# Delta-attention phase: how far ahead each batch's projection and operand preparation is scheduled

A Trainium2 kernel in raw Bass, reviewed for correctness before it was run.

## The reference

~~~python
import numpy as np
import jax
import jax.numpy as jnp
def _softmax(x, axis=-1):
    return jax.nn.softmax(x, axis=axis)
def _gelu(x):
    return jax.nn.gelu(x, approximate=True)
def _silu(x):
    return jax.nn.silu(x)
def _sigmoid(x):
    return jax.nn.sigmoid(x)
def _layernorm(x, axis=-1, eps=1e-05):
    m = jnp.mean(x, axis=axis, keepdims=True)
    v = jnp.var(x, axis=axis, keepdims=True)
    return (x - m) / jnp.sqrt(v + eps)
def _scatter_add(tgt, idx, src, axis=0):
    return tgt.at[idx].add(src)
def _segment_sum(src, seg, n):
    return jax.ops.segment_sum(src, seg, n)
kernel_name = 'mk_hybrid_d1_jaxref_r8_268060'
def setup_inputs(seed: int=0):
    np.random.seed(seed)
    _w = jnp.asarray
    def _L0_attn_a_setup():
        import jax, jax.numpy as jnp
        import numpy as np
        B, S = (2, 256)
        HIDDEN, MLP = (128, 256)
        N_STATE, DT_RANK, CONV_K = (16, 64, 4)
        def _causal_depthwise_conv(u, conv_w, conv_b):
            u_pad = jnp.pad(u, ((0, 0), (CONV_K - 1, 0), (0, 0)))
            seq = u.shape[1]
            y = sum((u_pad[:, k:k + seq, :] * conv_w[:, k] for k in range(CONV_K)))
            return y + conv_b
        def _selective_scan(u, A_log, x_proj_w, dt_proj_w, dt_proj_b, D_skip):
            xp = u @ x_proj_w
            delta = jax.nn.softplus(xp[..., :DT_RANK] @ dt_proj_w + dt_proj_b)
            Bm = xp[..., DT_RANK:DT_RANK + N_STATE]
            Cm = xp[..., DT_RANK + N_STATE:]
            A = -jnp.exp(A_log)
            dA = jnp.exp(delta[..., None] * A)
            dBu = delta[..., None] * Bm[:, :, None, :] * u[..., None]
            def step(h, inp):
                dA_t, dBu_t, C_t = inp
                h = dA_t * h + dBu_t
                y = jnp.einsum('bdn,bn->bd', h, C_t)
                return (h, y)
            h0 = jnp.zeros((u.shape[0], u.shape[2], N_STATE), u.dtype)
            _, ys = jax.lax.scan(step, h0, (dA.transpose(1, 0, 2, 3), dBu.transpose(1, 0, 2, 3), Cm.transpose(1, 0, 2)))
            return ys.transpose(1, 0, 2) + u * D_skip
        key = jax.random.key(seed)
        ks = jax.random.split(key, 14)
        s = 0.02
        return {'x': jax.random.normal(ks[0], (B, S, HIDDEN), jnp.float32), 'W1': jax.random.normal(ks[1], (HIDDEN, MLP), jnp.float32) * s, 'b1': jnp.zeros((MLP,), jnp.float32), 'W2': jax.random.normal(ks[2], (HIDDEN, MLP), jnp.float32) * s, 'b2': jnp.zeros((MLP,), jnp.float32), 'conv_w': jax.random.normal(ks[3], (MLP, CONV_K), jnp.float32) * s, 'conv_b': jnp.zeros((MLP,), jnp.float32), 'A_log': jnp.log(jnp.broadcast_to(jnp.arange(1, N_STATE + 1, dtype=jnp.float32), (MLP, N_STATE))), 'x_proj_w': jax.random.normal(ks[4], (MLP, DT_RANK + 2 * N_STATE), jnp.float32) * s, 'dt_proj_w': jax.random.normal(ks[5], (DT_RANK, MLP), jnp.float32) * s, 'dt_proj_b': jnp.full((MLP,), -4.0, jnp.float32), 'D_skip': jnp.ones((MLP,), jnp.float32), 'Wo': jax.random.normal(ks[6], (MLP, HIDDEN), jnp.float32) * s, 'bo': jnp.zeros((HIDDEN,), jnp.float32)}
    _L0_attn_a_in = _L0_attn_a_setup()
    def _L0_attn_b_setup():
        import jax, jax.numpy as jnp
        import numpy as np
        HID = 128
        NH = 16
        HD = HID // NH
        RD = int(HD * 0.25)
        B = 2
        S = 256
        ROPE_BASE = 10000.0
        def _rotary_tables(seq_len):
            inv_freq = 1.0 / ROPE_BASE ** (jnp.arange(0, RD, 2, dtype=jnp.float32) / RD)
            t = jnp.arange(seq_len, dtype=jnp.float32)
            freqs = jnp.outer(t, inv_freq)
            emb = jnp.concatenate([freqs, freqs], axis=-1)
            return (jnp.cos(emb)[None, None], jnp.sin(emb)[None, None])
        def _rotate_half(x):
            x1, x2 = jnp.split(x, 2, axis=-1)
            return jnp.concatenate([-x2, x1], axis=-1)
        key = jax.random.key(seed)
        ks = jax.random.split(key, 4)
        hidden_states = jax.random.normal(ks[0], (B, S, HID), jnp.float32)
        Wqkv = jax.random.normal(ks[1], (3 * HID, HID), jnp.float32) * HID ** (-0.5)
        bqkv = jnp.zeros((3 * HID,), jnp.float32)
        Wd = jax.random.normal(ks[2], (HID, HID), jnp.float32) * HID ** (-0.5)
        bd = jnp.zeros((HID,), jnp.float32)
        return {'hidden_states': hidden_states, 'Wqkv': Wqkv, 'bqkv': bqkv, 'Wd': Wd, 'bd': bd}
    _L0_attn_b_in = _L0_attn_b_setup()
    def _L0_ffn_setup():
        import jax, jax.numpy as jnp
        import numpy as np
        B, S, H, NH, E, F = (4, 128, 128, 16, 8, 512)
        D = H // NH
        EPS = 1e-05
        def _layernorm(x, g, b):
            mu = jnp.mean(x, axis=-1, keepdims=True)
            var = jnp.var(x, axis=-1, keepdims=True)
            return (x - mu) * jax.lax.rsqrt(var + EPS) * g + b
        key = jax.random.key(seed)
        ks = jax.random.split(key, 16)
        s = 0.02
        return {'x': jax.random.normal(ks[0], (B, S, H), jnp.float32), 'ln1_g': jnp.ones((H,), jnp.float32), 'ln1_b': jnp.zeros((H,), jnp.float32), 'ln2_g': jnp.ones((H,), jnp.float32), 'ln2_b': jnp.zeros((H,), jnp.float32), 'wq': jax.random.normal(ks[1], (H, H), jnp.float32) * s, 'bq': jnp.zeros((H,), jnp.float32), 'wk': jax.random.normal(ks[2], (H, H), jnp.float32) * s, 'bk': jnp.zeros((H,), jnp.float32), 'wv': jax.random.normal(ks[3], (H, H), jnp.float32) * s, 'bv': jnp.zeros((H,), jnp.float32), 'wo': jax.random.normal(ks[4], (H, H), jnp.float32) * s, 'bo': jnp.zeros((H,), jnp.float32), 'gate_w': jax.random.normal(ks[5], (H, E), jnp.float32) * s, 'gate_b': jnp.zeros((E,), jnp.float32), 'w1': jax.random.normal(ks[6], (E, H, F), jnp.float32) * s, 'b1': jnp.zeros((E, F), jnp.float32), 'w2': jax.random.normal(ks[7], (E, F, H), jnp.float32) * s, 'b2': jnp.zeros((E, H), jnp.float32)}
    _L0_ffn_in = _L0_ffn_setup()
    _d = {'L0_attn_a_x': _L0_attn_a_in['x'], 'L0_attn_a_W1': _L0_attn_a_in['W1'], 'L0_attn_a_b1': _L0_attn_a_in['b1'], 'L0_attn_a_W2': _L0_attn_a_in['W2'], 'L0_attn_a_b2': _L0_attn_a_in['b2'], 'L0_attn_a_conv_w': _L0_attn_a_in['conv_w'], 'L0_attn_a_conv_b': _L0_attn_a_in['conv_b'], 'L0_attn_a_A_log': _L0_attn_a_in['A_log'], 'L0_attn_a_x_proj_w': _L0_attn_a_in['x_proj_w'], 'L0_attn_a_dt_proj_w': _L0_attn_a_in['dt_proj_w'], 'L0_attn_a_dt_proj_b': _L0_attn_a_in['dt_proj_b'], 'L0_attn_a_D_skip': _L0_attn_a_in['D_skip'], 'L0_attn_a_Wo': _L0_attn_a_in['Wo'], 'L0_attn_a_bo': _L0_attn_a_in['bo'], 'L0_attn_b_Wqkv': _L0_attn_b_in['Wqkv'], 'L0_attn_b_bqkv': _L0_attn_b_in['bqkv'], 'L0_attn_b_Wd': _L0_attn_b_in['Wd'], 'L0_attn_b_bd': _L0_attn_b_in['bd'], 'L0_ffn_ln1_g': _L0_ffn_in['ln1_g'], 'L0_ffn_ln1_b': _L0_ffn_in['ln1_b'], 'L0_ffn_ln2_g': _L0_ffn_in['ln2_g'], 'L0_ffn_ln2_b': _L0_ffn_in['ln2_b'], 'L0_ffn_wq': _L0_ffn_in['wq'], 'L0_ffn_bq': _L0_ffn_in['bq'], 'L0_ffn_wk': _L0_ffn_in['wk'], 'L0_ffn_bk': _L0_ffn_in['bk'], 'L0_ffn_wv': _L0_ffn_in['wv'], 'L0_ffn_bv': _L0_ffn_in['bv'], 'L0_ffn_wo': _L0_ffn_in['wo'], 'L0_ffn_bo': _L0_ffn_in['bo'], 'L0_ffn_gate_w': _L0_ffn_in['gate_w'], 'L0_ffn_gate_b': _L0_ffn_in['gate_b'], 'L0_ffn_w1': _L0_ffn_in['w1'], 'L0_ffn_b1': _L0_ffn_in['b1'], 'L0_ffn_w2': _L0_ffn_in['w2'], 'L0_ffn_b2': _L0_ffn_in['b2']}
    _x0 = _d['L0_attn_a_x']
    _d['L0_attn_a_x'] = jax.random.normal(jax.random.fold_in(jax.random.key(seed), 1), (4, 512, 128), dtype=_x0.dtype)
    del _x0
    return _d
def reference(L0_attn_a_x, L0_attn_a_W1, L0_attn_a_b1, L0_attn_a_W2, L0_attn_a_b2, L0_attn_a_conv_w, L0_attn_a_conv_b, L0_attn_a_A_log, L0_attn_a_x_proj_w, L0_attn_a_dt_proj_w, L0_attn_a_dt_proj_b, L0_attn_a_D_skip, L0_attn_a_Wo, L0_attn_a_bo, L0_attn_b_Wqkv, L0_attn_b_bqkv, L0_attn_b_Wd, L0_attn_b_bd, L0_ffn_ln1_g, L0_ffn_ln1_b, L0_ffn_ln2_g, L0_ffn_ln2_b, L0_ffn_wq, L0_ffn_bq, L0_ffn_wk, L0_ffn_bk, L0_ffn_wv, L0_ffn_bv, L0_ffn_wo, L0_ffn_bo, L0_ffn_gate_w, L0_ffn_gate_b, L0_ffn_w1, L0_ffn_b1, L0_ffn_w2, L0_ffn_b2):
    def _L0_attn_a_ref(x, W1, b1, W2, b2, conv_w, conv_b, A_log, x_proj_w, dt_proj_w, dt_proj_b, D_skip, Wo, bo):
        import jax, jax.numpy as jnp
        import numpy as np
        B, S = (2, 256)
        HIDDEN, MLP = (128, 256)
        N_STATE, DT_RANK, CONV_K = (16, 64, 4)
        def _causal_depthwise_conv(u, conv_w, conv_b):
            u_pad = jnp.pad(u, ((0, 0), (CONV_K - 1, 0), (0, 0)))
            seq = u.shape[1]
            y = sum((u_pad[:, k:k + seq, :] * conv_w[:, k] for k in range(CONV_K)))
            return y + conv_b
        def _selective_scan(u, A_log, x_proj_w, dt_proj_w, dt_proj_b, D_skip):
            xp = u @ x_proj_w
            delta = jax.nn.softplus(xp[..., :DT_RANK] @ dt_proj_w + dt_proj_b)
            Bm = xp[..., DT_RANK:DT_RANK + N_STATE]
            Cm = xp[..., DT_RANK + N_STATE:]
            A = -jnp.exp(A_log)
            dA = jnp.exp(delta[..., None] * A)
            dBu = delta[..., None] * Bm[:, :, None, :] * u[..., None]
            def step(h, inp):
                dA_t, dBu_t, C_t = inp
                h = dA_t * h + dBu_t
                y = jnp.einsum('bdn,bn->bd', h, C_t)
                return (h, y)
            h0 = jnp.zeros((u.shape[0], u.shape[2], N_STATE), u.dtype)
            _, ys = jax.lax.scan(step, h0, (dA.transpose(1, 0, 2, 3), dBu.transpose(1, 0, 2, 3), Cm.transpose(1, 0, 2)))
            return ys.transpose(1, 0, 2) + u * D_skip
        gate = jax.nn.sigmoid(x @ W2 + b2)
        u = x @ W1 + b1
        u = jax.nn.sigmoid(_causal_depthwise_conv(u, conv_w, conv_b))
        y = _selective_scan(u, A_log, x_proj_w, dt_proj_w, dt_proj_b, D_skip)
        return y * gate @ Wo + bo
    def _L0_attn_b_ref(hidden_states, Wqkv, bqkv, Wd, bd):
        import jax, jax.numpy as jnp
        import numpy as np
        HID = 128
        NH = 16
        HD = HID // NH
        RD = int(HD * 0.25)
        B = 2
        S = 256
        ROPE_BASE = 10000.0
        def _rotary_tables(seq_len):
            inv_freq = 1.0 / ROPE_BASE ** (jnp.arange(0, RD, 2, dtype=jnp.float32) / RD)
            t = jnp.arange(seq_len, dtype=jnp.float32)
            freqs = jnp.outer(t, inv_freq)
            emb = jnp.concatenate([freqs, freqs], axis=-1)
            return (jnp.cos(emb)[None, None], jnp.sin(emb)[None, None])
        def _rotate_half(x):
            x1, x2 = jnp.split(x, 2, axis=-1)
            return jnp.concatenate([-x2, x1], axis=-1)
        b, s, _ = hidden_states.shape
        qkv = hidden_states @ Wqkv.T + bqkv
        qkv = qkv.reshape(b, s, 3, NH, HD).transpose(2, 0, 3, 1, 4)
        q, k, v = (qkv[0], qkv[1], qkv[2])
        cos, sin = _rotary_tables(s)
        q_rot, q_pass = (q[..., :RD], q[..., RD:])
        k_rot, k_pass = (k[..., :RD], k[..., RD:])
        q_rot = q_rot * cos + _rotate_half(q_rot) * sin
        k_rot = k_rot * cos + _rotate_half(k_rot) * sin
        q = jnp.concatenate([q_rot, q_pass], axis=-1)
        k = jnp.concatenate([k_rot, k_pass], axis=-1)
        scale = HD ** (-0.5)
        logits = jnp.einsum('bhqd,bhkd->bhqk', q, k) * scale
        causal_mask = jnp.triu(jnp.full((s, s), -jnp.inf, dtype=logits.dtype), 1)
        probs = jax.nn.softmax(logits + causal_mask, axis=-1)
        L = jnp.eye(s, dtype=probs.dtype) - jnp.tril(probs, -1)
        rhs = jnp.diagonal(probs, axis1=-2, axis2=-1)[..., None] * v
        A = jax.scipy.linalg.solve_triangular(L, rhs, lower=True)
        attn_output = A.transpose(0, 2, 1, 3).reshape(b, s, HID)
        return attn_output @ Wd.T + bd
    def _L0_ffn_ref(x, ln1_g, ln1_b, ln2_g, ln2_b, wq, bq, wk, bk, wv, bv, wo, bo, gate_w, gate_b, w1, b1, w2, b2):
        import jax, jax.numpy as jnp
        import numpy as np
        B, S, H, NH, E, F = (4, 128, 128, 16, 8, 512)
        D = H // NH
        EPS = 1e-05
        def _layernorm(x, g, b):
            mu = jnp.mean(x, axis=-1, keepdims=True)
            var = jnp.var(x, axis=-1, keepdims=True)
            return (x - mu) * jax.lax.rsqrt(var + EPS) * g + b
        b, s, h = x.shape
        hn = _layernorm(x, ln1_g, ln1_b)
        q = (hn @ wq + bq).reshape(b, s, NH, D).transpose(0, 2, 1, 3)
        k = (hn @ wk + bk).reshape(b, s, NH, D).transpose(0, 2, 1, 3)
        v = (hn @ wv + bv).reshape(b, s, NH, D).transpose(0, 2, 1, 3)
        scores = jnp.einsum('bhqd,bhkd->bhqk', q, k) / jnp.sqrt(jnp.float32(D))
        attn = jax.nn.softmax(scores, axis=-1)
        o = jnp.einsum('bhqk,bhkd->bhqd', attn, v)
        o = o.transpose(0, 2, 1, 3).reshape(b, s, h)
        x = x + (o @ wo + bo)
        hn2 = _layernorm(x, ln2_g, ln2_b).reshape(-1, h)
        logits = hn2 @ gate_w + gate_b
        idx = jnp.argmax(logits, axis=-1)
        mid = jax.nn.relu(jnp.einsum('th,ehf->etf', hn2, w1) + b1[:, None, :])
        y = jnp.einsum('etf,efh->eth', mid, w2) + b2[:, None, :]
        moe = y[idx, jnp.arange(hn2.shape[0])]
        return x + moe.reshape(b, s, h)
    x = L0_attn_a_x
    x = x + _L0_attn_a_ref(_layernorm(x, axis=-1), L0_attn_a_W1, L0_attn_a_b1, L0_attn_a_W2, L0_attn_a_b2, L0_attn_a_conv_w, L0_attn_a_conv_b, L0_attn_a_A_log, L0_attn_a_x_proj_w, L0_attn_a_dt_proj_w, L0_attn_a_dt_proj_b, L0_attn_a_D_skip, L0_attn_a_Wo, L0_attn_a_bo)
    x = x + _L0_ffn_ref(_layernorm(x, axis=-1), L0_ffn_ln1_g, L0_ffn_ln1_b, L0_ffn_ln2_g, L0_ffn_ln2_b, L0_ffn_wq, L0_ffn_bq, L0_ffn_wk, L0_ffn_bk, L0_ffn_wv, L0_ffn_bv, L0_ffn_wo, L0_ffn_bo, L0_ffn_gate_w, L0_ffn_gate_b, L0_ffn_w1, L0_ffn_b1, L0_ffn_w2, L0_ffn_b2)
    x = x + _L0_attn_b_ref(_layernorm(x, axis=-1), L0_attn_b_Wqkv, L0_attn_b_bqkv, L0_attn_b_Wd, L0_attn_b_bd)
    x = x + _L0_ffn_ref(_layernorm(x, axis=-1), L0_ffn_ln1_g, L0_ffn_ln1_b, L0_ffn_ln2_g, L0_ffn_ln2_b, L0_ffn_wq, L0_ffn_bq, L0_ffn_wk, L0_ffn_bk, L0_ffn_wv, L0_ffn_bv, L0_ffn_wo, L0_ffn_bo, L0_ffn_gate_w, L0_ffn_gate_b, L0_ffn_w1, L0_ffn_b1, L0_ffn_w2, L0_ffn_b2)
    return x
_drawn_inputs = setup_inputs
def setup_inputs(seed=0):
    import zlib
    import numpy as np
    out = dict(_drawn_inputs(seed))
    spreads = {'L0_attn_a_b1': (0.0, 0.8),
     'L0_attn_a_b2': (0.0, 0.8),
     'L0_attn_a_conv_b': (0.0, 0.8),
     'L0_attn_a_dt_proj_b': (-4.0, 0.6),
     'L0_attn_a_D_skip': (1.0, 0.6),
     'L0_attn_a_bo': (0.0, 0.1),
     'L0_attn_b_bqkv': (0.0, 0.1),
     'L0_attn_b_bd': (0.0, 0.1),
     'L0_ffn_ln1_g': (1.0, 0.6),
     'L0_ffn_ln1_b': (0.0, 0.8),
     'L0_ffn_ln2_g': (1.0, 0.2),
     'L0_ffn_ln2_b': (0.0, 0.307),
     'L0_ffn_bq': (0.0, 0.8),
     'L0_ffn_bk': (0.0, 0.8),
     'L0_ffn_bv': (0.0, 0.329),
     'L0_ffn_bo': (0.0, 0.1),
     'L0_ffn_gate_b': (0.0, 0.1),
     'L0_ffn_b1': (0.0, 0.325),
     'L0_ffn_b2': (0.0, 0.1)}
    factors = {'L0_attn_a_W1': 8.0,
     'L0_attn_a_W2': 4.566,
     'L0_attn_a_conv_w': 8.0,
     'L0_attn_a_A_log': 5.707,
     'L0_attn_a_x_proj_w': 6.351,
     'L0_attn_a_dt_proj_w': 8.0,
     'L0_ffn_wq': 8.0,
     'L0_ffn_wk': 8.0,
     'L0_ffn_wv': 4.43}
    for name, (base, spread) in spreads.items():
        noise = np.random.default_rng([zlib.crc32(name.encode()), seed]).standard_normal(out[name].shape)
        drawn = base * np.exp(spread * noise) if base else spread * noise
        out[name] = jnp.asarray(drawn.astype(out[name].dtype))
    for name, factor in factors.items():
        out[name] = (out[name] * factor).astype(out[name].dtype)
    return out
~~~

## The kernel before

This version passed the check below.

Parts that the change does not touch are left out, as marked.

~~~python
from contextlib import ExitStack, contextmanager
from itertools import zip_longest
import numpy as np
import concourse.bass as bass
import concourse.mybir as mybir
F32 = mybir.dt.float32
U32 = mybir.dt.uint32
BF16 = mybir.dt.bfloat16
ALU = mybir.AluOpType
ACT = mybir.ActivationFunctionType
AX = mybir.AxisListType
P = 128
B, S, H = 4, 512, 128
T = B * S
TPB = S // P
TILES = T // P
EPS = 1e-5
MLP, N_STATE, DT_RANK, CONV_K = 256, 16, 64, 4
HALVES = MLP // P
NH, HD = 16, 8
E, F = 8, 512
FT = F // P
SCALE = float(HD) ** -0.5
SLOTS = TILES + E - 1
CAP = T
REGION_ROWS = E * CAP + (E - 1) * P
ROW_COLS = H + 1
WALL = F + FT * H + FT + H
VEC = {}
# ... lines 30 to 34 left out
NVEC = sum(n for _, n in VEC.values())
ROW = {}
for _name, _n in (("m_bo", H), ("f_bo", H), ("gate_b", E), ("d_bv", H), ("d_bd", H)):
    ROW[_name] = (sum(n for _, n in ROW.values()), _n)
NROW = sum(n for _, n in ROW.values())
def lay_out(inputs):
# ... lines 41 to 51 left out
    def rotary(fn, other):
        angle = np.tile(np.arange(S, dtype=np.float32), (P, 1))
# ... lines 54 to 64 left out
    arrays = {
# ... lines 66 to 81 left out
        "all_before": np.ones((P, P), bf16), "tile_edges": np.tile(np.arange(TILES, dtype=np.float32) * P, (P, 1)),
        "slot_ids": np.tile(np.arange(SLOTS, dtype=np.float32), (P, 1)),
        "slot_rows": np.tile(np.arange(SLOTS, dtype=np.float32) * P, (P, 1)),
        "regions": np.tile(np.arange(E, dtype=np.float32) * CAP, (P, 1)),
# ... lines 86 to 88 left out
        "expert_before": np.tile(np.tril(np.ones((E, E), np.float32), -1).reshape(1, -1), (P, 1)),
        "countdown": np.tile(E - np.arange(E, dtype=np.float32), (P, 1)),
# ... lines 91 to 95 left out
        "in_block": np.tile(np.eye(BLK, dtype=np.float32), (BLKS, 1)),
        "ident_b": np.eye(P).astype(bf16), "mask_up": (np.triu(np.ones((P, P)), 1) * -1e30).astype(bf16),
        "mask_diag4": np.tile(np.triu(np.ones((P, P)), 0) * -1e30, (1, TPB)).astype(bf16),
        "ones_at": np.tile(np.eye(GROUPS, HEAD_COLS, dtype=np.float32), (P, 1, 1)), "ones": np.ones((PARTS, NH * S), bf16),
        "pad": np.stack([np.zeros((P // 2, NH * S)),
                         np.tile(np.isin(np.arange(P // 2, P), np.arange(SHIFT_AT, SHIFT_AT + PARTS))[:, None], (1, NH * S))]).astype(bf16),
# ... lines 102 to 134 left out
ON_POOL = tuple(n for n in range(N_STATE) if n % 3 == 1)
ON_DVE = tuple(n for n in range(N_STATE) if n % 3 != 1)
# ... lines 137 to 140 left out
def mamba_phase(core, nc):
    sem, x_sb = core.sem, core.x
    core.regions_blank = nc.alloc_semaphore("regions_blank")
    with ExitStack() as ctx:
        def sb(name, shape, dt=F32):
            return ctx.enter_context(nc.sbuf_tensor("m_" + name, shape, dt))
        ps = ctx.enter_context(nc.psum_tensor("m_ps", [P, 8 * S], F32))
# ... lines 148 to 151 left out
        XT, U_IN, G_IN, XP, DT = 0, 1, 3, 5, 6
        DECAY, H_BANK, Y = 0, 4, 6
        AHEAD = 4
        CHUNK = 2
        CHUNKS = N_STATE // CHUNK
        RING = 7
        HC_DVE, H_POOL = 3, 2
        ROWS = DT_RANK + 2 * N_STATE
        STEPS_ALL = B * N_STATE
        ON_VECTOR = (0, 2)
        CONV_STEPS = CONV_K * HALVES
        DEFERRED = (2, 3)
        DEFERRED_AT = 1
# ... lines 165 to 170 left out
        A = sb("A", [P, HALVES, N_STATE])
# ... lines 172 to 176 left out
        PAD = S + CONV_K - 1
# ... lines 178 to 729 left out
LN_NAMES = ("stats", "mv", "var", "rstd", "done")
PARTS = 3
QK_ROWS = PARTS * PARTS * HD
SHIFT_ROWS = QK_ROWS + PARTS
SHIFT_AT = 96
HEAD_COLS = 32
GROUP = P // HEAD_COLS
GROUPS = NH // GROUP
# ... lines 738 to 756 left out
UNITS = NH * TPB
LAG = 32
QUARTERS = 4
EARLY = ((B - 1) * S - (E - 1) * P) // P
LATE = SLOTS - EARLY
IN_QUARTER = UNITS // QUARTERS
AT_TURN_MAXIMA = (18, 34, 51, 66)
AT_SPLIT_MAXIMA = (16, 32, 48, 64)
AT_TURN_GROUP = (55, 71, 86, 102)
STEPS = GROUPS * TPB
SCORE_BANKS = 3
MAX_BANKS = 3
STAGES = 3
V_COLS = HD + 1
V_ROW = NH * V_COLS + HEAD_COLS - V_COLS + 1
def ffn_phase(core, nc, tag, stores=False):
# ... lines 773 to 775 left out
    with ExitStack() as ctx:
        def sb(name, shape, dt=F32):
            return ctx.enter_context(nc.sbuf_tensor(tag + name, shape, dt))
        ps = ctx.enter_context(nc.psum_tensor(tag + "ps", [P, 8, 512], F32))
        MAXQ, SCORE, O_BANK, SIDE = (0, 1, 2), (3, 4, 5), 6, 7
        XT_BANK, UP_BANK, DOWN_BANK = (0, 1), (2, 3), (4, 5)
# ... lines 782 to 880 left out
        SPLIT_OPS = 2 * PARTS - 1
# ... lines 882 to 924 left out
        QK = slice(0, QK_ROWS)
        QKS = slice(0, SHIFT_ROWS)
# ... lines 927 to 1649 left out
BLK = 16
BLKS = P // BLK
TURNS = BLKS - 1
PADDED = GROUPS * (GROUP * HEAD_COLS + HD)
TURNED = GROUPS * (HEAD_COLS + HD)
SPAN = 2 * BLK
SPANS = P // SPAN
LATER_COLS = [P - SPAN * r - BLK for r in range(SPANS)]
LATER_AT = [sum(LATER_COLS[:r]) for r in range(SPANS)]
MT_COLS = sum(LATER_COLS)
HOPS = 2 * SPANS - 1
HOP_AFTER = {3: 1, 5: 2, 7: 3, 9: 4, 10: 5, 11: 6, 12: 7}
HOOKS = 2 * TURNS
LEAD = 6
MT_HOOKS = (9, 10, 11, 12)
MT_HOOKS_FIRST = (3, 4, 5, 6)
CASTS_AT = {3: ((0, 0),), 4: ((0, 1),), 5: ((1, 0),), 6: ((1, 1),), 7: ((2, 0),), 8: ((2, 1),)}
RESTS_AT = {4: ((0, 0),), 5: ((0, 1),), 6: ((1, 0),), 7: ((1, 1),)}
FIRST_COLS = (slice(0, P), slice(P, 2 * P), slice(2 * P, S))
def delta_phase(core, nc):
    x_sb, w = core.x, core.w
    q_scr, k_scr = core.q_scr, core.k_scr
    with ExitStack() as ctx:
        def sb(name, shape, dt=F32):
            return ctx.enter_context(nc.sbuf_tensor("d_" + name, shape, dt))
        ps = ctx.enter_context(nc.psum_tensor("d_ps", [P, 8, 512], F32))
        STEP, TURN, TO_ACT, TO_DVE = (0, 1), 2, (3, 4), (5, 6, 7)
        stats = sb("stats", [P, TPB, 6])
        mv = sb("mv", [P, TPB, 2])
        var_eps = sb("var", [P, TPB])
        rstd = sb("rstd", [P, TPB])
        qk = sb("qk", [P, 2, S])
        swap = sb("swap", [P, 2, S])
        rest = sb("rest", [P, 2, S])
        xh = swap[:, 0, :].rearrange("p (t h) -> p t h", t=TPB)
        hT = rest[:, 0, :]
        part = sb("part", [P, 2, PARTS, S], BF16)
        q_op = sb("q_op", [P, NH, S], BF16)
        k_op = sb("k_op", [P, NH, S], BF16)
        shift_rows = slice(SHIFT_AT, SHIFT_AT + PARTS)
        v_raw = sb("v_raw", [P, 3, TPB, NH, HD])
        vn = sb("vn", [P, 4, NH, HD])
        row_min = sb("row_min", [P, 2, NH])
        min_part = sb("min_part", [P, PARTS, NH], BF16)
        min_rest = sb("min_rest", [P, NH])
        max_part = sb("max_part", [PARTS * NH, P], BF16)
        sii = sb("sii", [P, 2, TPB, NH])
        diff = sb("diff", [P, NH])
        eii = sb("eii", [P, 4, NH])
        e_nat = sb("e_nat", [P, 3, NH, P])
        e_off = [None] + [sb(f"e_off{t}", [P, NH, t, P]) for t in range(1, TPB)]
        z_col = sb("z_col", [P, 2, NH])
        z_off = sb("z_off", [P, P])
        z_spread = sb("z_spread", [P, BLKS, NH])
        zi_blk = sb("zi_blk", [P, BLK])
        e_blk = sb("e_blk", [P, BLK, BLK])
        unit_blk = sb("unit_blk", [P, BLK, BLK])
        prod = sb("prod", [P, BLK, BLK])
        xT_blk = sb("xT_blk", [P, BLK, BLK])
        z_half = sb("z_half", [P, 2, BLK])
        diag = sb("diag", [P, BLK, 2, NH])
        diagT = sb("diagT", [P, BLK, 2, BLK])
        xz = sb("xz", [P, BLK, 2, BLK])
        xzT = sb("xzT", [P, BLK, 2, NH])
        xT = sb("xT", [P, 2, NH, P])
        mT = sb("mT", [P, 2, GROUPS, MT_COLS])
        g_pad = sb("g_pad", [P, PADDED])
        a_hop = sb("a_hop", [P, TURNED])
        a_all = sb("a_all", [P, TPB - 1, PADDED])
        gT = sb("gT", [P, P])
        aT = sb("aT", [P, 2, P])
        names = ("set zero_set pad_in ln_stats ln_mv ln_var ln_rstd ln_done swapped rot1 rot2 rot3 prod_out split_q split_k parts_stored "
                 "first_in0 first_in1 first_in2 op_in0 op_in1 op_in2 op_in3 bias_out m_split diff_out eii_out vn_out m_in_even m_in_odd sums_out z_out z_spread z_half diag_out diag_turned e_in "
                 "blk_step xz_turned x_in g_ps gT_sb gn_ps gn_sb at_ps hop_in at_sb an_ps an_sb "
                 "act_ps act_out dve_ps dve_out").split()
        s = {n: core.sem("d_" + n) for n in names}
        TILES_N = B * TPB
        OFF_GROUPS = [0, NH // 4, NH // 2, NH]
        DIAG_GROUPS = NH // 4
        GROUPS_OF = [DIAG_GROUPS + n for n in OFF_GROUPS]
        BLK_STEPS = 2 * BLK - 1
        SPLIT_OPS = 2 * PARTS - 1
        def bt(n):
            return n // TPB, n % TPB
        def split_of(i):
            return s[("split_q", "split_k")[i]]
        def shift_in(n):
            return s["m_in_odd" if n % 2 else "m_in_even"]
        def later_tiles(n):
            b, t = bt(n)
            return b * (TPB - 1) + t
        def rows_of(t):
            return slice(t * P, (t + 1) * P)
        def of_head(t, hd):
            return t[:, hd * HEAD_COLS:(hd + 1) * HEAD_COLS]
        def own_cols(t):
            return t.rearrange("p (g c) -> p g c", g=GROUPS)[:, :, 0:P].rearrange(
                "p g (q c) -> p g q c", q=GROUP)[:, :, :, 0:HD]
        def by_group(t):
            return t.rearrange("p (g q) d -> p g q d", g=GROUPS)
        def step_bank(n):
            return ps[:, STEP[n % 2], 0:P]
        def turned_cols():
            return ps[:, TURN, 0:P].rearrange("p (q g d) -> p g q d", q=GROUP, g=GROUPS)
        def hop_span(k):
            r = (k - 1) // 2
            return slice(r * SPAN, (r + 1) * SPAN)
        def turned_tiles(n):
            b, t = bt(n)
            return b * (TPB - 1) + min(t + 1, TPB - 1)
        def in_program(n):
            return 0 <= n < TILES_N
        def heads_at_once(n):
            return max(1, GROUP // (n % TPB + 1)) if n % TPB < 2 else 1
        def maxima_in(n, h):
            first, second = n + 3, n + 4
            if in_program(first) and first % TPB == 0:
                return [(first, g) for g in {3: (0,), 4: (1,), 5: (2, 3)}.get(h, ())] + (
                    [(second, g) for g in {6: (0, 1), 7: (2, 3), 8: (4, 5), 9: (6, 7)}.get(h, ())])
            if in_program(second) and second % TPB == 1:
                return [(second, g) for g in {6: (0, 1), 7: (2, 3), 8: (4, 5), 9: (6, 7)}.get(h, ())]
            if in_program(second) and second % TPB >= 2 and h <= 9:
                start = (0, 1, 2, 4, 6, 8, 10, 12, 14, 15, 16)
                return [(second, g) for g in range(start[h], start[h + 1])]
            return []
        def maxima_done(n, h):
            first, second = n + 3, n + 4
            if in_program(first) and first % TPB == 0 and h == 6:
                return first
            if in_program(second) and second % TPB == 1 and h == 10:
                return second
            if in_program(second) and second % TPB >= 2 and h == 10:
                return second
            return None
        def block_sums_in(n, h):
            first, second = n + 2, n + 3
            if second == 0:
                return [(0, 2 * (h - 11)), (0, 2 * (h - 11) + 1)] if h in (11, 12) else []
            if first == 0:
                return [(1, 2 * (h - 8)), (1, 2 * (h - 8) + 1)] if h in (8, 9) else []
            if in_program(first) and first % TPB == 0 and h < 2:
                return [(first, h + 2)]
            if in_program(second) and second % TPB == 0 and h >= 12:
                return [(second, h - 12)]
            if in_program(second) and second % TPB and h in (8, 9, 12, 13):
                return [(second, (8, 9, 12, 13).index(h))]
            return []
        def mt_in(n, h):
            hooks = MT_HOOKS_FIRST if n == -1 else MT_HOOKS
            return hooks.index(h) if in_program(n + 1) and h in hooks else None
        def scores_in(n, h):
            m = n + 3
            if not in_program(m):
                return []
            t = m % TPB
            if m == 0:
                return [2 * (h - 9), 2 * (h - 9) + 1] if h in (9, 10) else []
            if t == 0:
                return [h - 10] if 10 <= h else []
            if m == 2:
                return list(range(2 * (h - 4), min(2 * (h - 3), GROUPS_OF[t]))) if h >= 4 else []
            each = t if t != 2 else 2
            return list(range(each * (h - 2), min(each * (h - 1), GROUPS_OF[t]))) if h >= 2 else []
        def own_scores_end(m):
            return next((m - 3, h) for h in range(HOOKS) if DIAG_GROUPS - 1 in scores_in(m - 3, h))
        def hooks_after(place, more):
            return place[0] + (place[1] + more) // HOOKS, (place[1] + more) % HOOKS
        def gathered_at(m, r):
            return own_scores_end(m) if m == 0 else hooks_after(own_scores_end(m), 1 + r)
        def blocks_turned_at(m):
            return (-3, 13) if m == 0 else hooks_after(own_scores_end(m), 1 + SPANS)
        def inverse_turned_at(m):
            return (-1, 2) if m == 0 else (m - 1, 4)
        def spread_out_at(m, r):
            return (-1, 2) if m == 0 else (m - 1, 5 + r)
        def values_at(b):
            return (1 - LEAD, 2) if b == 0 else (TPB * b - LEAD - ahead(b), 13)
        def sums_at(m):
            return (-2, 10) if m == 1 else (m - 2, 0)
        def turned_sums_at(m):
            return (-2, 12) if m == 1 else (m - 2, 2)
        def spread_at(m):
            return {0: (-3, 13), 1: (-2, 13)}.get(m, (m - 2, 3))
        def own_sum_at(m):
            return {0: (-3, 13), 1: (-2, 12)}.get(m, (m - 2, 0 if m % TPB else 1))
        def inverted_at(m):
            return {0: (-2, 1), 1: (-1, 1)}.get(m, (m - 2, 4))
        def batch_at(place, n, h):
            return next((b for b in range(B) if place(b) == (n, h)), None)
        def tile_at(place, n, h):
            return next((m for m in (n + 2, n + 3) if in_program(m) and place(m) == (n, h)), None)
        def later_tile_at(place, n, h):
            m = tile_at(place, n, h)
            return m if m is not None and m % TPB else None
        def quarters_at(place, n, h):
            return [(m, r) for m in range(n + 1, n + 4) if in_program(m) for r in range(SPANS) if place(m, r) == (n, h)]
        def block_work_at(place, n, h):
            return next((m for m in range(n + 1, n + 4) if in_program(m) and place(m) == (n, h)), None)
        def begins_early(n):
            return in_program(n) and n % TPB >= 2
        def ahead(b):
            return (0, 1, 3, 4, 4)[b]
        def goes_on(n, lead):
            return next((b for b in range(B + 1) if TPB * b - lead - ahead(b) == n), None)
        def starts_in(n, lead):
            b = goes_on(n, lead)
            return b if b != B else None
        act_place, dve_place = {}, {}
        def act_use(kind, n, i=0):
            act_place[kind, n, i] = len(act_place)
        def dve_use(kind, n, i=0):
            dve_place[kind, n, i] = len(dve_place)
        for n in range(-LEAD, TILES_N):
            if n >= 1:
                dve_use("output", n - 1)
            for h in range(HOOKS):
                if later_tile_at(turned_sums_at, n, h) is not None:
                    dve_use("turned_sums", later_tile_at(turned_sums_at, n, h))
                if starts_in(n, 4) is not None and h == 7:
                    dve_use("own", starts_in(n, 4))
                if tile_at(inverted_at, n, h) is not None:
                    dve_use("sums_by_block", tile_at(inverted_at, n, h))
                if maxima_done(n, h - 1) is not None:
                    act_use("shifts", maxima_done(n, h - 1))
                for m, hd in maxima_in(n, h):
                    dve_use("maximum", m, hd)
                if batch_at(values_at, n, h) is not None:
                    dve_use("values", batch_at(values_at, n, h))
                for i in scores_in(n, h):
                    act_use("score", n + 3, i)
                if mt_in(n, h) is not None:
                    act_use("mt", n + 1, mt_in(n, h))
                if later_tile_at(sums_at, n, h) is not None:
                    act_use("sums", later_tile_at(sums_at, n, h))
                if goes_on(n, LEAD) is not None and h == 12:
                    act_use("hT", goes_on(n, LEAD))
                if goes_on(n, 5) is not None and h in (0, 1):
                    act_use("qk", goes_on(n, 5), h)
        dve_use("output", TILES_N - 1)
        def in_act(kind, n, i=0):
            return act_place[kind, n, i] + 1
        def in_dve(kind, n, i=0):
            return dve_place[kind, n, i] + 1
        def act_bank(kind, n, i=0):
            return ps[:, TO_ACT[act_place[kind, n, i] % 2], :]
        def dve_bank(kind, n, i=0):
            return ps[:, TO_DVE[dve_place[kind, n, i] % 3], :]
        def all_scores(n):
            return in_act("score", n, GROUPS_OF[n % TPB] - 1)
        def own_block_scores(n):
            return in_act("score", n, DIAG_GROUPS - 1)
        def all_mt(n):
            return in_act("mt", n, len(MT_HOOKS) - 1)
        def all_maxima(n):
            return in_dve("maximum", n, NH // heads_at_once(n) - 1)
        def previous_later(n):
            return n - 1 if (n - 1) % TPB else n - 2
        with nc.Block() as block:
            @block.gpsimd
            def _(pool):
                def inverse_root(b):
                    pool.wait_ge(s["ln_var"], b + 1)
                    nc.gpsimd.tensor_tensor(rstd[:, :], var_eps[:, :], core.minus_half[:, 0:TPB],
                                            ALU.pow).then_inc(s["ln_rstd"], 1)
                def output_bias(b):
                    tiles = slice(b * TPB, (b + 1) * TPB)
                    pool.wait_ge(s["ln_done"], b + 1)
                    nc.gpsimd.tensor_tensor(x_sb[:, tiles, :], x_sb[:, tiles, :],
                                            row(core, "d_bd").unsqueeze(1).to_broadcast([P, TPB, H]),
                                            ALU.add).then_inc(s["bias_out"], 1)
                def inverse_block(n):
                    done = BLK_STEPS * n
                    pool.wait_ge(s["dve_out"], in_dve("sums_by_block", n))
                    pool.wait_ge(s["e_in"], n + 1)
                    nc.gpsimd.tensor_tensor(xT_blk[:, :, :], e_blk[:, :, :],
                                            zi_blk[:, :].unsqueeze(1).to_broadcast([P, BLK, BLK]),
                                            ALU.mult).then_inc(s["blk_step"], 1)
                    for j in range(1, BLK - 1):
                        rest_cols = BLK - 1 - j
                        pool.wait_ge(s["blk_step"], done + 2 * j - 1)
                        nc.gpsimd.tensor_tensor(prod[:, 0:j, 0:rest_cols],
                                                xT_blk[:, 0:j, j:j + 1].to_broadcast([P, j, rest_cols]),
                                                xT_blk[:, j:j + 1, j + 1:BLK].to_broadcast([P, j, rest_cols]),
                                                ALU.mult).then_inc(s["blk_step"], 1)
                        pool.wait_ge(s["blk_step"], done + 2 * j)
                        nc.gpsimd.tensor_tensor(xT_blk[:, 0:j, j + 1:BLK], xT_blk[:, 0:j, j + 1:BLK], prod[:, 0:j, 0:rest_cols],
                                                ALU.add).then_inc(s["blk_step"], 1)
                    pool.wait_ge(s["blk_step"], done + 2 * BLK - 3)
                    nc.gpsimd.tensor_tensor(xT_blk[:, :, :], xT_blk[:, :, :], unit_blk[:, :, :], ALU.add).then_inc(s["blk_step"], 1)
                    pool.wait_ge(s["blk_step"], done + 2 * BLK - 2)
                    pool.wait_ge(s["z_half"], n + 1)
                    if n >= 1:
                        pool.wait_ge(s["xz_turned"], n)
                    nc.gpsimd.tensor_tensor(xz[:, :, :, :].rearrange("p i a c -> p a c i"),
                                            xT_blk[:, :, :].unsqueeze(1).to_broadcast([P, 2, BLK, BLK]),
                                            z_half[:, :, :].unsqueeze(3).to_broadcast([P, 2, BLK, BLK]),
                                            ALU.mult).then_inc(s["blk_step"], 1)
                for n in range(-LEAD, TILES_N):
                    if goes_on(n, LEAD) is not None:
                        inverse_root(goes_on(n, LEAD))
                    if n == 1 - LEAD:
                        for i in range(2):
                            pool.wait_ge(split_of(i), SPLIT_OPS)
                        nc.gpsimd.memset(xT[:, :, :, :], 0.0).then_inc(s["zero_set"], 1)
                        nc.gpsimd.memset(a_all[:, :, :], 0.0).then_inc(s["zero_set"], 1)
                    if n == -2:
                        pool.wait_ge(s["set"], 4)
                    if in_program(n + 2):
                        inverse_block(n + 2)
                    if starts_in(n, LEAD) is not None:
                        output_bias(starts_in(n, LEAD))
            @block.sync
            def _(sp):
                def store_parts(b):
                    for j in range(PARTS):
                        for i, scr in enumerate((q_scr[b, j], k_scr[b, :, j])):
                            sp.wait_ge(split_of(i), b * SPLIT_OPS + 2 * j + 1)
                            sp.dma_start(scr.rearrange("d h s -> h d s"), part[:, i, j, :]).then_inc(s["parts_stored"], 16)
                def first_queries():
                    sp.wait_ge(s["parts_stored"], 16 * 2 * PARTS)
                    sp.wait_ge(s["pad_in"], 32)
                    for piece, cols in enumerate(FIRST_COLS[:2]):
                        for i in range(PARTS):
                            sp.dma_start(q_op[i:QK_ROWS:PARTS, :, cols], query_columns(q_scr[0, :, :, :, cols])).then_inc(
                                s[f"first_in{piece}"], 16)
                def operands(b, g):
                    sp.wait_ge(s["parts_stored"], 16 * 2 * PARTS * (b + 1))
                    sp.wait_ge(s["act_ps"], in_act("score", b * TPB - 1, DIAG_GROUPS + (g + 1) * GROUP - 1))
                    heads = slice(g * GROUP, (g + 1) * GROUP)
                    sp.dma_start(q_op[0:QK_ROWS, heads, :], query_rows(q_scr[b, :, :, heads, :])).then_inc(
                        s[f"op_in{g}"], 16)
                    for i in range(PARTS):
                        sp.dma_start(k_op[rows_of_part(i), heads, :], key_rows(k_scr[b, :, :, heads, :])).then_inc(
                            s[f"op_in{g}"], 16)
                def shifts(n):
                    t = n % TPB
                    sp.wait_ge(s["act_out"], in_act("shifts", n))
                    sp.dma_start(q_op[shift_rows, :, rows_of(t)], max_part[:, :]).then_inc(shift_in(n), 16)
                for i, op in enumerate((q_op, k_op)):
                    sp.dma_start(op[P // 2:P, :, :], core.dram["pad"][i].rearrange("j (h s) -> j h s", h=NH)).then_inc(
                        s["pad_in"], 16)
                for n in range(-LEAD, TILES_N):
                    if in_program(n + 3) and (n + 3) % TPB == 0:
                        shifts(n + 3)
                    if in_program(n + 4) and n >= 0 and n % TPB == 0:
                        for g in range(GROUPS):
                            operands((n + 4) // TPB, g)
                    if in_program(n + 4) and (n + 4) % TPB != 0:
                        shifts(n + 4)
                    if goes_on(n, 4) is not None:
                        store_parts(goes_on(n, 4))
                    if n == -4:
                        first_queries()
                sp.wait_ge(s["parts_stored"], 16 * 2 * PARTS * (B + 1))
            @block.scalar
            def _(act):
                def turned_in(b):
                    act.wait_ge(s["act_ps"], in_act("hT", b))
                    if b >= 1:
                        act.wait_ge(s["split_q"], SPLIT_OPS * b)
                    if b < B:
                        nc.scalar.copy(hT, act_bank("hT", b)).then_inc(s["act_out"], 1)
                    else:
                        nc.scalar.activation(hT, act_bank("hT", b), ACT.Identity, bias=vec(core, "ln1_b"),
                                             scale=vec(core, "ln1_g")).then_inc(s["act_out"], 1)
                def biased(b, i):
                    act.wait_ge(s["act_ps"], in_act("qk", b, i))
                    if b >= 1:
                        act.wait_ge(split_of(i), SPLIT_OPS * (b - 1) + 2)
                    nc.scalar.activation(qk[:, i, :], act_bank("qk", b, i), ACT.Identity,
                                         bias=vec(core, (("dbq", "dbk") if b < B else ("bq", "bk"))[i])).then_inc(
                                             s["act_out"], 1)
                def split_cast(b, j, i):
                    done = b * SPLIT_OPS
                    if j == 0:
                        if b < B:
                            act.wait_ge(s["rot3"], 2 * b + i + 1)
                        else:
                            act.wait_ge(s["act_out"], in_act("qk", b, i))
                        act.wait_ge(s["parts_stored"], 16 * 2 * PARTS * b)
                    else:
                        act.wait_ge(split_of(i), done + 2 * j)
                    nc.scalar.copy(part[:, i, j, :], (rest if j else qk)[:, i, :]).then_inc(split_of(i), 1)
                def first_keys():
                    act.wait_ge(s["parts_stored"], 16 * 2 * PARTS)
                    act.wait_ge(s["pad_in"], 32)
                    for piece, cols in enumerate(FIRST_COLS):
                        for i in range(PARTS):
                            act.dma_start(k_op[rows_of_part(i), :, cols], key_rows(k_scr[0, :, :, :, cols])).then_inc(
                                s[f"first_in{piece}"], 16)
                        if piece == 2:
                            for i in range(PARTS):
                                act.dma_start(q_op[i:QK_ROWS:PARTS, :, cols], query_columns(q_scr[0, :, :, :, cols])).then_inc(
                                    s[f"first_in{piece}"], 16)
                def own_exponential(n):
                    act.wait_ge(s["diff_out"], n + 1)
                    if n >= 4:
                        act.wait_ge(s["z_out"], n - 3)
                    nc.scalar.activation(eii[:, n % 4, :], diff[:, :], ACT.Exp, scale=SCALE).then_inc(s["eii_out"], 1)
                def exponential(n, i):
                    b, t = bt(n)
                    if i == 0 and n >= 3:
# ... lines 2052 to 2616 left out
def semaphores_of_phase(core, nc):
    handles = []
    def allocate(name):
        handles.append(nc.alloc_semaphore(name))
# ... lines 2621 to 2626 left out
def build(nc, arrays, layers=(0, 1, 2, 3)):
    core = Core()
    with ExitStack() as ctx:
        core.sem = nc.alloc_semaphore
        core.dram = {}
        for name, a in arrays.items():
            core.dram[name] = nc.dram_tensor(name, a.shape, mybir.dt.from_np(a.dtype), kind="ExternalInput").ap()
        core.out = nc.dram_tensor("out_0", [B, S, H], F32, kind="ExternalOutput").ap()
        def keep(name, shape, dt=F32):
            return ctx.enter_context(nc.sbuf_tensor(name, shape, dt))
# ... lines 2637 to 2641 left out
        for name, a in sorted(arrays.items(), key=lambda item: item[0].startswith("m_")):
            if name not in later:
                core.w[name] = (mamba_weights if name.startswith("m_") else ctx).enter_context(nc.sbuf_tensor("sb_" + name, list(a.shape), mybir.dt.from_np(a.dtype)))[
                    tuple(slice(None) for _ in a.shape)]
        core.vec, core.rows, core.ident = core.w["vec"], core.w["rows"], core.w["ident"]
        core.q_scr = nc.dram_tensor("q_scr", [B + 1, PARTS, HD, NH, S], BF16, kind="Internal").ap()
        core.k_scr = nc.dram_tensor("k_scr", [B + 1, HD, PARTS, NH, S], BF16, kind="Internal").ap()
        core.rows_scr = {tag: nc.dram_tensor(tag + "rows_scr", [REGION_ROWS, ROW_COLS], F32, kind="Internal").ap()
                         for tag in ("f1_", "f3_")}
        core.y_scr = nc.dram_tensor("y_scr", [T + REGION_ROWS, H], F32, kind="Internal").ap()
        core.bc_scr = nc.dram_tensor("bc_scr", [B, 2 * N_STATE, S], F32, kind="Internal").ap()
# ... lines 2653 to 2678 left out
~~~

## The change

The delta phase runs one software pipeline over sixteen tiles. The layer norm, projections, rotation, splitting and storing of each batch's queries and keys are placed some tiles ahead of the batch's first tile, and `ahead(b)` adds an extra lead per batch. The change gives batch 1 the same base lead as batch 0, so its preparation starts one tile later and leaves the opening tiles to batch 0. Since every engine derives its program and its bank numbers from the same placement functions, the table entry is the only edit.

~~~diff
--- before.py
+++ after.py
@@ -1847,9 +1847,9 @@
             return next((m for m in range(n + 1, n + 4) if in_program(m) and place(m) == (n, h)), None)
         def begins_early(n):
             return in_program(n) and n % TPB >= 2
         def ahead(b):
-            return (0, 1, 3, 4, 4)[b]
+            return (0, 0, 3, 4, 4)[b]
         def goes_on(n, lead):
             return next((b for b in range(B + 1) if TPB * b - lead - ahead(b) == n), None)
         def starts_in(n, lead):
             b = goes_on(n, lead)
~~~

## The check

The check is the build for the chip, then a run in the instruction-level simulator with its race detector on. The run must end, and the outputs must be finite and agree with the reference within bounds. The ways it can end:

A. it passes
B. a data race: two accesses to the same memory (SBUF, PSUM or DRAM) that nothing orders, a PSUM bank conflict among them
C. a semaphore race: a wait that different increments can meet, or an increment or clear that is not ordered with a wait and can change what the wait sees
D. deadlock or hang: instructions wait on each other for ever, whether the build finds the cycle, the simulator stops, or the run times out
E. NaN or inf turns up in an output or on the way
F. wrong values: finite, but they differ from the reference by more than the check allows
G. a read of memory that was never written or still holds another tile's data, or an access out of bounds
H. the build refuses the kernel: no space, an operand or instruction that the hardware rules do not allow, or a check of the builder such as low-precision accumulation
I. the chip stops the program with an error

## The review, before the run

**What moves.** `goes_on(n, lead)` solves `TPB * b - lead - ahead(b) == n`. For batches 0 to 4 the trips are:
- lead 6: before -6, -3, -1, 2, 6; after -6, **-2**, -1, 2, 6
- lead 5: before -5, -2, 0, 3, 7; after -5, **-1**, 0, 3, 7
- lead 4: before -4, -1, 1, 4, 8; after -4, **0**, 1, 4, 8

`values_at(1)` moves from (-3, 13) to (-2, 13). No two batches share a trip at one lead, so `goes_on` and `batch_at` still find every batch.

**Consumers that do not move.** Scores, maxima, shifts and operand loads are tied to the tile number, not to `ahead`. Batch 1's first tile is 4. Its scores start at n = 1, h = 10 and its maxima at n = 1, h = 3. Its operands are loaded by the sync engine at n = 0, through `if in_program(n + 4) and n >= 0 and n % TPB == 0`.

**Sync queue, trip n = 0 (least trusted).** The order inside one trip is `shifts(n + 3)`, then `operands(...)`, then `shifts(n + 4)`, then `store_parts(goes_on(n, 4))`.

At n = 0 the first `shifts` is skipped, because 3 % 4 is not 0. Next comes `operands(1, 0)`, whose first line is `sp.wait_ge(s["parts_stored"], 16 * 2 * PARTS * (b + 1))`. With b = 1 and PARTS = 3 that is 192.

The increments visible for `parts_stored` come from `store_parts`: six DMAs of 16, or 96 per batch. The closing wait `16 * 2 * PARTS * (B + 1)` is exactly five batches' worth, so no other source is expected. `store_parts(0)` at n = -4 brings the count to 96.

Before the change, `store_parts(1)` stood at n = -1 and was queued before this wait. Now `goes_on(0, 4)` returns 1, so `store_parts(1)` is in the same trip but after `operands(1, …)` on the same in-order instruction stream. The wait for 192 stands in front of the only DMAs that can lift the count from 96 to 192. The sync engine waits on itself.

**Spread.** Scalar's `split_cast(2, 0, i)` waits for `parts_stored >= 192` as well. `shifts(4)` and every later shift sit behind the blocked wait. Tile 4's scores need batch 1's operands, so the other engines run dry too. No slow timing rescues it, because the order is fixed in the program.

**Other batches.** Batch 2 stores at n = 1 and loads operands at n = 4. Batch 3 stores at 4 and loads at 8. Both are in the right order. Batch 0 uses `first_queries` at n = -4, called after `store_parts(0)` in that trip, and is safe.

**Shared scratch.** `xh` lives in `swap[:, 0, :]` and `hT` in `rest[:, 0, :]`. Batch 2's layer norm and batch 1's projection now share n = -1. `hT` is guarded by `act.wait_ge(s["split_q"], SPLIT_OPS * b)`. The guard of `xh` against batch 1's rotation is in lines not shown. A missing one would be a race slightly before the hang, and a wait in the wrong order would be another hang.

**Bank bookkeeping.** `act_use` and `dve_use` number their entries in loops over the same functions, so ticks and alternating banks shift consistently.

**Pool.** `inverse_root(1)` now precedes `inverse_block(0)` at n = -2. Batch 2 already has that arrangement at n = -1 with `inverse_block(1)`, so it should be harmless.

**Shapes, dtypes, numerics, space.** No tile, operand or formula changes.

Chances: A 4%, B 7%, C 2%, D 83%, E 1%, F 1%, G 1%, H 1%, I 0%.

Forecast: D

## The result

The version deadlocked.

~~~text
DeadlockException: Deadlock detected!
simulate(): machine quiescent with 10 timeline(s) still parked — deadlock:
  core 0 I-11479: parked on SemWait { wait: SyncWait { sync_type: semaphore, id: 108, ant_name: Some("d_ln_done"), wait_mode: sem_ge_imm, wait_value: Some(3), wait_reg: None }, receive_overhead_ns: 12 }
  core 0 I-7243: parked on SemWait { wait: SyncWait { sync_type: semaphore, id: 108, ant_name: Some("d_ln_done"), wait_mode: sem_ge_imm, wait_value: Some(3), wait_reg: None }, receive_overhead_ns: 35 }
  core 0 I-7245: parked on DeviceAcquire { device: Engine { engine: Pool, component: WAIT_STAGE }, role: OTHER, parts: DeviceParts { mask: 65535, mode: 0 } }
  core 0 I-8193: parked on SemWait { wait: SyncWait { sync_type: semaphore, id: 116, ant_name: Some("d_parts_stored"), wait_mode: sem_ge_imm, wait_value: Some(192), wait_reg: None }, receive_overhead_ns: 0 }
  core 0 I-8483: parked on SemWait { wait: SyncWait { sync_type: semaphore, id: 150, ant_name: Some("d_act_ps"), wait_mode: sem_ge_imm, wait_value: Some(40), wait_reg: None }, receive_overhead_ns: 4 }
  core 0 I-9703: parked on SemWait { wait: SyncWait { sync_type: semaphore, id: 152, ant_name: Some("d_dve_ps"), wait_mode: sem_ge_imm, wait_value: Some(54), wait_reg: None }, receive_overhead_ns: 7 }
  core 0 I-9704: parked on DeviceAcquire { device: Engine { engine: DVE, component: WAIT_STAGE }, role: OTHER, parts: DeviceParts { mask: 65535, mode: 0 } }
  core 0 I-9705: parked on DeviceAcquire { device: Engine { engine: DVE, component: WAIT_STAGE }, role: OTHER, parts: DeviceParts { mask: 65535, mode: 0 } }
  core 0 I-9706: parked on DeviceAcquire { device: Engine { engine: DVE, component: WAIT_STAGE }, role: OTHER, parts: DeviceParts { mask: 65535, mode: 0 } }
  core 0 I-9708: parked on DeviceAcquire { device: Engine { engine: DVE, component: WAIT_STAGE }, role: OTHER, parts: DeviceParts { mask: 65535, mode: 0 } }
  Core 0: PE waits for DVE, DVE waits for PE.
  Core 0: PE is stuck at I-11479 (EventSemaphore, just before kernel.py:2409): d_ln_done (Sem108) is 2 and must be >= 3. DVE I-9706 (TensorScalarPtr, kernel.py:2178) would add 1, but comes 3 instructions after I-9703, where DVE is stuck; 2 more instructions would add to it.
  Core 0: DVE is stuck at I-9703 (TensorScalarPtr, kernel.py:2178): d_dve_ps (Sem152) is 50 and must be >= 54. PE I-11489 (Matmult, kernel.py:2415) would add 1, but comes 9 instructions after I-11479, where PE is stuck; 177 more instructions would add to it.
[cut]
~~~

## The repair

A later version passed the same check. Against the failing version:

~~~diff
--- before.py
+++ after.py
@@ -1842,19 +1842,19 @@
             m = tile_at(place, n, h)
             return m if m is not None and m % TPB else None
         def quarters_at(place, n, h):
             return [(m, r) for m in range(n + 1, n + 4) if in_program(m) for r in range(SPANS) if place(m, r) == (n, h)]
         def block_work_at(place, n, h):
             return next((m for m in range(n + 1, n + 4) if in_program(m) and place(m) == (n, h)), None)
         def begins_early(n):
             return in_program(n) and n % TPB >= 2
         def ahead(b):
-            return (0, 0, 3, 4, 4)[b]
+            return (0, 0, 2, 4, 4)[b]
         def goes_on(n, lead):
             return next((b for b in range(B + 1) if TPB * b - lead - ahead(b) == n), None)
         def starts_in(n, lead):
             b = goes_on(n, lead)
             return b if b != B else None
         act_place, dve_place = {}, {}
         def act_use(kind, n, i=0):
             act_place[kind, n, i] = len(act_place)
         def dve_use(kind, n, i=0):
@@ -1986,23 +1986,25 @@
                     sp.wait_ge(s["act_out"], in_act("shifts", n))
                     sp.dma_start(q_op[shift_rows, :, rows_of(t)], max_part[:, :]).then_inc(shift_in(n), 16)
                 for i, op in enumerate((q_op, k_op)):
                     sp.dma_start(op[P // 2:P, :, :], core.dram["pad"][i].rearrange("j (h s) -> j h s", h=NH)).then_inc(
                         s["pad_in"], 16)
                 for n in range(-LEAD, TILES_N):
                     if in_program(n + 3) and (n + 3) % TPB == 0:
                         shifts(n + 3)
                     if in_program(n + 4) and n >= 0 and n % TPB == 0:
+                        if goes_on(n, 4) == (n + 4) // TPB:
+                            store_parts((n + 4) // TPB)
                         for g in range(GROUPS):
                             operands((n + 4) // TPB, g)
                     if in_program(n + 4) and (n + 4) % TPB != 0:
                         shifts(n + 4)
-                    if goes_on(n, 4) is not None:
+                    if goes_on(n, 4) is not None and n != 0:
                         store_parts(goes_on(n, 4))
                     if n == -4:
                         first_queries()
                 sp.wait_ge(s["parts_stored"], 16 * 2 * PARTS * (B + 1))
             @block.scalar
             def _(act):
                 def turned_in(b):
                     act.wait_ge(s["act_ps"], in_act("hT", b))
                     if b >= 1:
~~~

## Which parts matter

Each of these was run through the same check:

- only the part of the repair at lines 1851 to 1851 (from `return (0, 0, 3, 4, 4)[b]`) of the failing version: deadlocked, as before
- only the part of the repair at lines 1995 to 1995 (from `for g in range(GROUPS):`) of the failing version: deadlocked, as before
- only the part of the repair at lines 1999 to 1999 (from `if goes_on(n, 4) is not None:`) of the failing version: deadlocked, as before
- the repair without its part at lines 1851 to 1851 (from `return (0, 0, 3, 4, 4)[b]`) of the failing version: deadlocked, as before
- the repair without its part at lines 1995 to 1995 (from `for g in range(GROUPS):`) of the failing version: deadlocked, as before
- the repair without its part at lines 1999 to 1999 (from `if goes_on(n, 4) is not None:`) of the failing version: failed with a data race ("RaceCondition: Single-core race (core 0) / WRITE(q_scr) without proper synchronization with prior op READ(q_scr) that updates d_op_in0 to 16, but this WRITE only waited on d_op_in0 >= 0 since its last clear or decrement (10 increments before that are not counted). Both are SDMA packets (numbered per (queue, engine) ring, over the whole run, in the order their producers registered them): prior is packets on HWDGE queue of SP (qSPDynamicHW) engines 0,1,2,3,4,5,6,7,8,9,10,11 (#236 on engine 0); current is packets on HWDGE queue of SP (qSPDynamicHW) engines ")

## Why

At least two separate wait cycles follow from `return (0, 0, 3, 4, 4)[b]`. Each alone stops the kernel.

**Sync engine.** Lead 4 of batch 1 is trip 4 - 4 - 0 = 0, formerly -1. In trip 0 `operands(1, g)` comes first and `store_parts(goes_on(n, 4))` comes later on the same stream. `operands` opens with `sp.wait_ge(s["parts_stored"], 16 * 2 * PARTS * (b + 1))`, which is 192. Batch 0 supplied 96, and the missing 96 come from the `store_parts(1)` behind the wait. The message shows an instruction parked on `d_parts_stored`, waiting for 192.

**PE and DVE.** This is the cycle the tool names. Counting `dve_use` entries in the failing version:
- `values` 0 and `own` 0 take places 0 and 1.
- Trip -3 adds 12 maxima, at places 2 to 13.
- Trip -2 adds 19 entries, at 14 to 32.
- Trip -1 adds 17 entries up to h = 9, at 33 to 49. Then `values` 2 at h = 13 takes place 50.
- Trip 0 holds `turned_sums` 2 at 51, `sums_by_block` 2 at 52 and `own` 1 (h = 7) at 53.

So `d_dve_ps` >= 54 equals `in_dve("own", 1)`. The value 50 means PE has stopped in trip -1 between h = 9 and h = 13. The `hT` use of batch 2 falls there, at h = 12. Counting `act_use` the same way puts `hT` 2 at place 39, so the parked wait `d_act_ps` >= 40 is `turned_in(2)` on the scalar engine.

On PE, the wait I-11479 for `d_ln_done` >= 3 comes first and the matmuls up to `own` 1 come after it. On DVE, I-9703, waiting for 54, comes first. I-9706, which would raise `d_ln_done` to 3, comes three instructions later. PE therefore waits for DVE and DVE for PE. In the version before, `own` 1 sat at (-1, 7), ahead of `hT` 2 at (-1, 12).

**The orders required.** `own` of batch b - 1 must precede `hT` of batch b. That gives 4b - 6 - ahead(b) >= 4(b - 1) - 4 - ahead(b - 1), so `ahead` may rise by at most 2 per batch. The old table rises by 1, 2, 1, 0. The failing one rises by 0, 3, 1, 0. The wait number shows this dependence only for batch 2; extending it to the other batches is inference. Separately, with stores after operands in the trip, `ahead(1)` must be at least 1.

**The repair.** Line 1851, `(0, 0, 2, 4, 4)`, moves `hT` 2 to trip 0, h = 12, behind `own` 1 at h = 7. The rises become 0, 2, 2, 0, and the PE/DVE cycle is gone. The insertion before `for g in range(GROUPS):` puts `store_parts(1)` ahead of `operands(1, g)`. The `n != 0` test removes the second call in that trip.

The runs of parts agree that all three are needed. Line 1851 alone deadlocks, since the sync order remains. The repair without 1851 deadlocks, since the PE/DVE cycle remains. Without the insertion, the `n != 0` test drops batch 1's stores altogether, and it deadlocks. Without the `n != 0` test, batch 1 is stored twice, and the second write of `q_scr` races with the operand read. These are cures of order; no wait was removed.

**Not settled.** The DVE code at line 2178 is left out. That normalisation waits for `own` because `xh` shares `swap` with the product being summed is an inference. The messages of the partial deadlocks are not shown.

## On a chip

It would hang a chip as well, whatever the timing: the sync wait stands ahead of its own supply in program order, and the waits on PE and DVE each stand ahead of what the other needs. This rests on the code, the tool message and the Trainium skill's "Debugging Trainium Hangs", which gives an unsatisfiable set of semaphore waits as a cause of kernel hangs.

## The review in hindsight

The letter was right, and the deciding step was placing `store_parts(1)` after `operands(1, …)` in trip 0 and counting 96 against 192. The parked wait and the partial runs confirm that this was one real cause.

It found only part. The review said "the other engines run dry too", which made the sync engine the source of the whole stall. In fact PE and DVE block each other, with PE still in trip -1, and the scalar engine is parked at `turned_in(2)`, before the `split_cast(2, 0, i)` wait the review cited.

The review came close with `xh`: "a wait in the wrong order would be another hang". The wait itself is in lines left out. The visible part was the order of uses, but the review closed that with "ticks and alternating banks shift consistently". Consistent numbering does not preserve relative order. Comparing `own` 1 at (0, 7) with `hT` 2 at (-1, 12), against (-1, 7) before, would have shown that two uses had swapped places on PE.

## What to carry to other kernels

When one entry of a schedule table moves, list the uses whose relative order changes on each in-order engine, and check every wait that relied on the old order, between neighbouring batches too. Inside one trip, read the calls in code order: a wait must not stand ahead of instructions on its own stream without which its count cannot be reached. After one cycle is found, look for a second; here curing either one alone still deadlocked.
